# A change to a kernel

A Trainium2 kernel in raw Bass. Each change is traced through the code before it is run; then its result is given, and at the end why.

## The inputs

From the reference program:

~~~python
kernel_name = 'mk_rec_standalone_d1_rec_r8_79e6eb'
_drawn_inputs = setup_inputs
def setup_inputs(seed: int=0):
    np.random.seed(seed)
    _w = jnp.asarray
    def _rec_inputs():
        import jax
        import jax.numpy as jnp
        _rk = jax.random.key(seed)
        r_x = jax.random.randint(jax.random.fold_in(_rk, 1), (1024, 32), 0, 1000, jnp.int32)
        return r_x
    r_x = _rec_inputs()
    def _L0_rec_setup():
        import jax, jax.numpy as jnp
        import numpy as np
        F = 32
        V = 1000
        D = 64
        B = 1024
        P = F * (F - 1) // 2
        IN = F * D + P
        H1, H2, OUT = (1024, 512, 1000)
        key = jax.random.key(seed)
        ks = jax.random.split(key, 8)
        x = jax.random.randint(ks[0], (B, F), 0, V)
        emb_tables = jax.random.normal(ks[1], (F, V, D), dtype=jnp.float32) * 0.05
        W1 = jax.random.normal(ks[2], (IN, H1), dtype=jnp.float32) * (1.0 / np.sqrt(IN))
        b1 = jnp.zeros((H1,), dtype=jnp.float32)
        W2 = jax.random.normal(ks[3], (H1, H2), dtype=jnp.float32) * (1.0 / np.sqrt(H1))
        b2 = jnp.zeros((H2,), dtype=jnp.float32)
        W3 = jax.random.normal(ks[4], (H2, OUT), dtype=jnp.float32) * (1.0 / np.sqrt(H2))
        b3 = jnp.zeros((OUT,), dtype=jnp.float32)
        return {'x': x, 'emb_tables': emb_tables, 'W1': W1, 'b1': b1, 'W2': W2, 'b2': b2, 'W3': W3, 'b3': b3}
    _L0_rec_all = _L0_rec_setup()
    _L0_rec_in = {k: v for k, v in _L0_rec_all.items() if k in ('emb_tables', 'W1', 'b1', 'W2', 'b2', 'W3', 'b3')}
    del _L0_rec_all
    return {'r_x': r_x, 'L0_rec_emb_tables': _L0_rec_in['emb_tables'], 'L0_rec_W1': _L0_rec_in['W1'], 'L0_rec_b1': _L0_rec_in['b1'], 'L0_rec_W2': _L0_rec_in['W2'], 'L0_rec_b2': _L0_rec_in['b2'], 'L0_rec_W3': _L0_rec_in['W3'], 'L0_rec_b3': _L0_rec_in['b3']}
def setup_inputs(seed=0):
    import zlib
    import numpy as np
    out = dict(_drawn_inputs(seed))
    spreads = {'L0_rec_b1': (0.0, 0.384), 'L0_rec_b2': (0.0, 0.312), 'L0_rec_b3': (0.0, 0.1)}
    factors = {'L0_rec_emb_tables': 5.513, 'L0_rec_W1': 5.502}
    for name, (base, spread) in spreads.items():
        noise = np.random.default_rng([zlib.crc32(name.encode()), seed]).standard_normal(out[name].shape)
        drawn = base * np.exp(spread * noise) if base else spread * noise
        out[name] = jnp.asarray(drawn.astype(out[name].dtype))
    for name, factor in factors.items():
        out[name] = (out[name] * factor).astype(out[name].dtype)
    return out
~~~

## The kernel

This version passes the check below.

~~~python
import concourse.bass as bass
from concourse import mybir
from contextlib import ExitStack
P = 128
B, F, V, D = 1024, 32, 1000, 64
H1, H2, OUT = 1024, 512, 1000
NB = 256
BLOCKS = B // NB
BT = NB // P
KT = F * D // P
GT = 14
LOOKED_UP = ((12, 13, 14, 15),) + ((14, 15),) * (BLOCKS - 1)
GATHERED = tuple((KT - len(tiles)) // 2 for tiles in LOOKED_UP)
VC = 8
HOTS = 2
QB = NB // 4
GROUPS = QB // 16
CROSS = 4
HO = OUT // 2
RAWS = 4
RING = 4
XRING = 16
AHEAD = 3
LOADS_AHEAD = 6
def schedule():
    def emb(n, *tiles):
        for k in tiles:
            yield ("emb", n, k)
    def l2(n, k):
        yield ("l2", n, k)
        if k % 2 == 1:
            yield ("h2", n, k // 2)
    def l3(n, k):
        if n >= 0:
            yield ("l3", n, k)
            if k % 2 == 1:
                yield ("out", n, k // 2)
    def first_block():
        yield ("ones", 0, 0)
        yield ("ones", 0, 1)
        for k in range(4):
            yield ("look", 0, 12 + k)
            yield ("tr", 0, k)
            if k < 3:
                yield ("ones", 0, 2 * k + 2)
            yield from emb(0, 12 + k)
            if k < 3:
                yield ("ones", 0, 2 * k + 3)
            yield from emb(0, k)
        yield ("tr", 0, 4)
        yield from emb(0, 4, 6)
        yield ("tr", 0, 5)
        yield from emb(0, 5)
    def later_block(n):
        yield from emb(n, 14)
        yield ("th", n - 1, 0)
        yield ("th", n - 1, 1)
        yield from emb(n, 0)
        yield ("th", n - 1, 2)
        yield ("tr", n, 1)
        yield from emb(n, 1)
        yield ("th", n - 1, 3)
        yield ("ones", n, 2)
        yield from l2(n - 1, 0)
        yield ("tr", n, 2)
        yield ("ones", n, 3)
        yield from emb(n, 2)
        yield from l2(n - 1, 1)
        yield ("look", n, 15)
        yield from emb(n, 3)
        yield from l2(n - 1, 2)
        yield ("tr", n, 3)
        yield from emb(n, 4)
        yield from l2(n - 1, 3)
        yield ("tr", n, 4)
        yield from emb(n, 15)
        yield from l3(n - 1, 0)
        yield ("tr", n, 5)
        yield from emb(n, 5)
        yield from l3(n - 1, 1)
        yield ("tr", n, 6)
        yield from emb(n, 6, 7)
    def products(n):
        more = n + 1 < BLOCKS
        yield ("gram", n)
        yield from emb(n, *((7, 8) if n == 0 else (8,)))
        if more:
            yield ("ones", n + 1, 0)
        yield from emb(n, 9)
        if more:
            yield ("ones", n + 1, 1)
        yield from emb(n, 10)
        yield ("move", n)
        yield from l3(n - 1, 2)
        yield from emb(n, 11)
        if n > 0:
            yield from emb(n, 12)
        yield ("pairs", n)
        if more:
            yield ("look", n + 1, 14)
        if n > 0:
            yield from emb(n, 13)
        if more:
            yield ("tr", n + 1, 0)
        for k in range(CROSS):
            yield ("pair", n, k)
        yield ("h1", n)
        if not more:
            yield ("th", n, 0)
            yield ("th", n, 1)
        yield from l3(n - 1, 3)
        if not more:
            yield ("th", n, 2)
            yield ("th", n, 3)
    yield from first_block()
    for n in range(BLOCKS):
        if n > 0:
            yield from later_block(n)
        yield from products(n)
    for k in range(4):
        yield from l2(BLOCKS - 1, k)
    for k in range(4):
        yield from l3(BLOCKS - 1, k)
def released_by(n, m):
    if n == 0:
        return None
    if m == 0:
        return ("gram", 0) if n == 1 else ("l2", n - 2, 3)
    done = (("emb", 0, 11), ("pair", 0, 0), ("pair", 0, 3), ("emb", 1, 14), ("l2", 0, 0), ("look", 1, 15)) if n == 1 else \
        (("gram", n - 1), ("emb", n - 1, 11), ("pair", n - 1, 0), ("emb", n, 14), ("l2", n - 1, 0), ("look", n, 15))
    return done[m - 1]
def recsys_kernel(nc, x, xt, tables, w1, w2, b2, w3, b3, ident_in, out):
    fp32, fp32r, i32 = mybir.dt.float32, mybir.dt.float32r, mybir.dt.int32
    ALU = mybir.AluOpType
    ACT = mybir.ActivationFunctionType
    ITEMS = list(schedule())
    STEPS = [item for item in ITEMS if item[0] in ("emb", "pair", "l2", "l3", "look")]
    STEP = {item: u for u, item in enumerate(STEPS)}
    SLOTS = [item for item in ITEMS if item[0] in ("tr", "look", "th")]
    SLOT = {item: i for i, item in enumerate(SLOTS)}
    TR = {item: i for i, item in enumerate(item for item in ITEMS if item[0] == "tr")}
    LOOK = {item: i for i, item in enumerate(item for item in ITEMS if item[0] == "look")}
    READY = {item: i for i, item in enumerate(item for item in ITEMS if item[0] in ("tr", "look"))}
    TH = {item: i for i, item in enumerate(item for item in ITEMS if item[0] == "th")}
    LOOKED = list(LOOK)
    OUTS = [item for item in ITEMS if item[0] == "out"]
    def used_after(*item):
        return STEP[item] + 1
    def grams_before(*item):
        return sum(o[0] == "gram" for o in ITEMS[:ITEMS.index(item)])
    def slots_before(item):
        return sum(ITEMS.index(slot) < ITEMS.index(item) for slot in SLOTS)
    def outs_before(item):
        return sum(ITEMS.index(o) < ITEMS.index(item) for o in OUTS)
    gd = nc.dram_tensor("gram_scratch", [4 * F, F, QB], fp32, kind="Internal").ap()
    ctx = ExitStack()
    with ctx:
        def sb(name, shape, dt):
            return ctx.enter_context(nc.sbuf_tensor(name, shape, dt))
        def pb(name, shape, dt):
            return ctx.enter_context(nc.psum_tensor(name, shape, dt))
        def sem(name):
            return ctx.enter_context(nc.semaphore(name))
        xi = sb("xi", [P, BLOCKS * BT, F], i32)
        offs = sb("offs", [P, BLOCKS * BT, F], i32)
        idx = sb("idx", [P, BLOCKS * BT, F], i32)
        ident = sb("ident", [P, P], fp32)
        b2s = sb("b2s", [P, H2 // P], fp32)
        b3s = sb("b3s", [P, OUT], fp32)
        warm = sb("warm", [P, 1], fp32)
        vali = sb("vali", [P, VC], i32)
        vals = sb("vals", [P, VC], fp32)
        xb = sb("xb", [P, 2, 2, NB], i32)
        hot = sb("hot", [P, HOTS, VC, NB], fp32r)
        gap = sb("gap", [P, 256], i32)
        emb = sb("emb", [P, 2, GT, BT, 2 * D], fp32)
        xhi = sb("xhi", [P, XRING, NB], fp32r)
        xlo = sb("xlo", [P, XRING, NB], fp32r)
        z = sb("z", [P, P // 4, 4, F], fp32)
        dg = sb("dg", [P, F, QB], fp32)
        gc = sb("gc", [P, 4, CROSS, QB], fp32)
        gchi = sb("gchi", [P, CROSS, NB], fp32r)
        gclo = sb("gclo", [P, CROSS, NB], fp32r)
        h1hi = sb("h1hi", [P, H1 // P, NB], fp32r)
        h1lo = sb("h1lo", [P, H1 // P, NB], fp32r)
        h2f = sb("h2f", [P, H2 // P, NB], fp32)
        h2hi = sb("h2hi", [P, H2 // P, NB], fp32r)
        h2lo = sb("h2lo", [P, H2 // P, NB], fp32r)
        res = sb("res", [P, 2, HO], fp32)
        wraw = sb("wraw", [P, RAWS, H1], fp32)
        wsplit = sb("wsplit", [P, RING, 2 * H1], fp32r)
        h1p = pb("h1p", [P, 4, 512], fp32)
        misc = pb("misc", [P, 4, 512], fp32)
        l2p = misc[:, 2:4, :]
        h1s = dg.rearrange("p j q -> p (j q)").rearrange("p (t o) -> p t o", t=BT)
        s_const = sem("s_const")
        s_b3 = sem("s_b3")
        s_x = sem("s_x")
        s_offs = sem("s_offs")
        s_idx = sem("s_idx")
        s_vali = sem("s_vali")
        s_vals = sem("s_vals")
        s_xb = [sem(f"s_xb{i}") for i in range(2)]
        s_hot = sem("s_hot")
        s_gap = sem("s_gap")
        s_emb = [[sem(f"s_emb{i}_{m}") for m in range(GT // 2)] for i in range(2)]
        s_raw = [sem(f"s_raw{r}") for r in range(RAWS)]
        s_whi = sem("s_whi")
        s_wlo = sem("s_wlo")
        s_used = sem("s_used")
        s_t = sem("s_t")
        s_xlo = sem("s_xlo")
        s_xhi = sem("s_xhi")
        s_ztr = sem("s_ztr")
        s_lookhi = sem("s_lookhi")
        s_zlook = sem("s_zlook")
        s_gram = sem("s_gram")
        s_dga = sem("s_dga")
        s_dgv = sem("s_dgv")
        s_gdw = sem("s_gdw")
        s_gc = sem("s_gc")
        s_gcones = sem("s_gcones")
        s_gchi = sem("s_gchi")
        s_gclo = sem("s_gclo")
        s_h1p = sem("s_h1p")
        s_h1s = sem("s_h1s")
        s_th = sem("s_th")
        s_h1hi = sem("s_h1hi")
        s_h1lo = sem("s_h1lo")
        s_h2f = sem("s_h2f")
        s_h2hi = sem("s_h2hi")
        s_h2lo = sem("s_h2lo")
        s_l3 = sem("s_l3")
        s_biased = sem("s_biased")
        s_sig = sem("s_sig")
        s_out = [sem(f"s_out{j}") for j in range(2)]
        block = ctx.enter_context(nc.Block())
        def width(kind):
            return 2 * HO if kind == "l3" else H1
        def whi(slot, w=H1):
            return wsplit[:, slot, 0:w]
        def wlo(slot, w=H1):
            return wsplit[:, slot, H1:H1 + w]
        def table_part(slot, half):
            return wsplit[:, slot, :].rearrange("p (g h d) -> p g h d", h=2, d=D)[:, :, half, :]
        def table_raw(u):
            return wraw[:, u % RAWS, :].rearrange("p (g d) -> p g d", d=D)
        def chunk_in_dram(kind, n, k):
            if kind == "emb":
                return w1[k]
            if kind == "pair":
                return w1[KT + k]
            return w2[k] if kind == "l2" else w3[k]
        def two_tiles(m):
            return slice(2 * m, 2 * m + 2)
        def bank_of(*item):
            return misc[:, SLOT[item] % 2, :].rearrange("p (k b) -> p k b", k=2)
        def by_quad(n, m, odd, t):
            half = bank_of("tr", n, m)[D * odd:D * (odd + 1), :, P * t:P * (t + 1)]
            return half.rearrange("d k (c q) -> d c q k", c=4)
        def z_of(m, odd, t):
            at = KT * odd + 2 * m
            return z[D * t:D * (t + 1), :, :, at:at + 2].rearrange("d q c k -> d c q k")
        def quads(half, t):
            return half[:, P * t:P * (t + 1)].rearrange("d (c q) -> d c q", c=4)
        def z_of_tile(k, odd, t):
            return z[D * t:D * (t + 1), :, :, KT * odd + k].rearrange("d q c -> d c q")
        def gram_diagonal(g, c):
            banks = misc[F * c:F * (c + 1), 2 * (g % 2):2 * (g % 2) + 2, :]
            return banks.rearrange("p t (q j) -> p j t q", q=8)[:, F * (c % 2):F * (c % 2 + 1), :, :]
        def dg_of(g, c):
            return dg[F * c:F * (c + 1), :, :].rearrange("p j (t q) -> p j t q", t=BT)[:, :, :, 8 * g:8 * g + 8]
        @block.sync
        def _(sp):
            def load(u):
                if u >= len(STEPS):
                    return
                kind, n, k = STEPS[u]
                if u >= RAWS:
                    sp.wait_ge(s_wlo, u - RAWS + 1)
                if kind == "look":
                    src = bass.AP(tensor=tables.tensor, offset=2 * k * V * D,
                                  ap=[[VC * D, P], [V * D, 2], [1, VC * D]])
                    sp.dma_start(wraw[:, u % RAWS, :].rearrange("p (f e) -> p f e", f=2),
                                 src).then_inc(s_raw[u % RAWS], 16)
                else:
                    sp.dma_start(wraw[:, u % RAWS, 0:width(kind)],
                                 chunk_in_dram(kind, n, k)).then_inc(s_raw[u % RAWS], 16)
            def load_x(i):
                if i >= len(LOOKED):
                    return
                _, n, k = LOOKED[i]
                if i >= 2:
                    sp.wait_ge(s_hot, 2 * (i - 1))
                src = bass.AP(tensor=xt.tensor, offset=2 * k * B + n * NB, ap=[[0, P], [B, 2], [1, NB]])
                sp.dma_start(xb[:, i % 2, :, :], src).then_inc(s_xb[i % 2], 16)
            sp.dma_start(xi[:], x).then_inc(s_x, 16)
            load_x(0)
            load(0)
            load(1)
            sp.dma_start(ident[:], ident_in).then_inc(s_const, 16)
            load_x(1)
            load(2)
            sp.dma_start(b2s[:], b2).then_inc(s_const, 16)
            for u in range(3, LOADS_AHEAD):
                load(u)
            for kind, n, *k in ITEMS:
                if (kind, n, *k) in STEP:
                    load(STEP[kind, n, k[0]] + LOADS_AHEAD)
                if kind == "look":
                    load_x(LOOK[kind, n, k[0]] + 2)
                if kind == "gram":
                    if n > 0:
                        sp.wait_ge(s_gc, 128 * n)
                    sp.wait_ge(s_dga, GROUPS * (n + 1))
                    sp.wait_ge(s_dgv, GROUPS * (n + 1))
                    sp.dma_start(gd, dg[:]).then_inc(s_gdw, 16)
                    if n == 0:
                        sp.dma_start(b3s[:], bass.AP(tensor=b3.tensor, offset=0, ap=[[0, P], [1, OUT]])).then_inc(s_b3, 16)
                if kind == "move":
                    sp.wait_ge(s_gdw, 16 * (n + 1))
                    if n > 0:
                        sp.wait_ge(s_gclo, n)
                    else:
                        sp.wait_ge(s_gcones, 1)
                    for kk in range(4):
                        for first, rows in ((0, 16), (16, F - 17)):
                            src = bass.AP(tensor=gd.tensor, offset=(CROSS * kk + 1 + (F + 1) * first) * QB,
                                          ap=[[(F + 1) * QB, rows], [F * F * QB, 4], [1, CROSS * QB]])
                            at = F * kk + first
                            sp.dma_start(gc[at:at + rows, :, :, :].rearrange("i c s q -> i c (s q)"),
                                         src).then_inc(s_gc, 16)
                if kind == "out":
                    half = k[0]
                    for t in range(BT):
                        sp.wait_ge(s_sig, 4 * n + 2 * half + t + 1)
                        sp.dma_start(out[n * NB + P * t:n * NB + P * (t + 1), HO * half:HO * (half + 1)],
                                     res[:, t, :]).then_inc(s_out[t], 16)
            for j in range(2):
                sp.wait_ge(s_out[j], 32 * BLOCKS)
        @block.gpsimd
        def _(pool):
            nc.gpsimd.iota(offs[:], [[0, BLOCKS * BT], [V, F]], base=0, channel_multiplier=0).then_inc(s_offs, 1)
            nc.gpsimd.iota(vali[:], [[1, VC]], base=0, channel_multiplier=VC).then_inc(s_vali, 1)
            pool.wait_ge(s_vali, 1)
            nc.gpsimd.tensor_copy(vals[:], vali[:]).then_inc(s_vals, 1)
            gathers = [(n, k, t, f) for n in range(BLOCKS) for k in range(2 * GATHERED[n])
                       for t in range(BT) for f in range(2)]
            gaps = 0
            for g, (n, k, t, f) in enumerate(gathers):
                if (k % 2, t, f) == (0, 0, 0) and released_by(n, k // 2) is not None:
                    done = released_by(n, k // 2)
                    if done[0] == "gram":
                        pool.wait_ge(s_gram, GROUPS * (done[1] + 1))
                    else:
                        pool.wait_ge(s_used, used_after(*done))
                if n == 0 and g > 0 and g % 2 == 0:
                    gaps += 1
                    nc.gpsimd.iota(gap[:], [[1, 256]], base=0, channel_multiplier=0).then_inc(s_gap, 1)
                    pool.wait_ge(s_gap, gaps)
                m = k // 2
                if g == 0:
                    pool.wait_ge(s_idx, 1)
                if (n, k, t, f) == (1, 0, 0, 0):
                    pool.wait_ge(s_idx, 2)
                if n >= 2 and (k % 2, t, f) == (0, 0, 0) and ("tr", n - 2, m) in TR:
                    pool.wait_ge(s_t, TR["tr", n - 2, m] + 1)
                nc.gpsimd.indirect_dma_start(
                    emb[:, n % 2, k, t, f * D:(f + 1) * D], None, tables,
                    bass.IndirectOffsetOnAxis(ap=idx[:, BT * n + t, 2 * k + f:2 * k + f + 1], axis=0),
                ).then_inc(s_emb[n % 2][m], 16)
        @block.scalar
        def _(act):
            def weight_hi(u):
                if u >= len(STEPS):
                    return
                w = width(STEPS[u][0])
                act.wait_ge(s_raw[u % RAWS], 16 * (u // RAWS + 1))
                if u >= RING:
                    act.wait_ge(s_used, u - RING + 1)
                if STEPS[u][0] == "look":
                    nc.scalar.copy(table_part(u % RING, 0), table_raw(u)).then_inc(s_whi, 1)
                else:
                    nc.scalar.copy(whi(u % RING, w), wraw[:, u % RAWS, 0:w]).then_inc(s_whi, 1)
            def transposed_hi(n, m):
                act.wait_ge(s_t, TR["tr", n, m] + 1)
                nc.scalar.copy(xhi[:, two_tiles(m), :], bank_of("tr", n, m)).then_inc(s_xhi, 1)
            def transposed_by_quad(n, m):
                act.wait_ge(s_xlo, READY["tr", n, m] + 1)
                for odd in range(2):
                    for t in range(BT):
                        last = nc.scalar.copy(z_of(m, odd, t), by_quad(n, m, odd, t))
                last.then_inc(s_ztr, 1)
            def looked_up_hi(n, k):
                act.wait_ge(s_used, used_after("look", n, k))
                read = bank_of("look", n, k)
                for f in range(2):
                    nc.scalar.copy(xhi[D * f:D * (f + 1), k, :], read[0:D, f, :])
                nc.scalar.copy(xlo[0:D, k, :], read[D:P, 0, :]).then_inc(s_lookhi, 1)
            def gram_copies(n):
                for g in range(GROUPS):
                    act.wait_ge(s_gram, GROUPS * n + g + 1)
                    for c in range(2):
                        last = nc.scalar.copy(dg_of(g, c), gram_diagonal(g, c))
                    last.then_inc(s_dga, 1)
            def pairs_hi(n):
                act.wait_ge(s_gc, 128 * (n + 1))
                if n > 0:
                    act.wait_ge(s_used, used_after("pair", n - 1, CROSS - 1))
                nc.scalar.copy(gchi[:].rearrange("p s (t c q) -> p (s t) c q", t=BT, c=4),
                               gc[:].rearrange("p c s (t q) -> p (s t) c q", t=BT)).then_inc(s_gchi, 1)
            def h1_out(n):
                act.wait_ge(s_gdw, 16 * (n + 1))
                for half in range(2):
                    for t in range(BT):
                        if (half, t) == (1, BT - 1):
                            act.wait_ge(s_used, used_after("pair", n, CROSS - 1))
                        else:
                            act.wait_ge(s_h1p, 3 * n + 2 * half + t + 1)
                        nc.scalar.activation(h1s[:, t, 512 * half:512 * (half + 1)], h1p[:, 2 * half + t, :],
                                             ACT.Relu).then_inc(s_h1s, 1)
            def h1_hi(n, m):
                act.wait_ge(s_th, TH["th", n, m] + 1)
                nc.scalar.copy(h1hi[:, two_tiles(m), :], bank_of("th", n, m)).then_inc(s_h1hi, 1)
            def h2_out(n, bank):
                act.wait_ge(s_used, used_after("l2", n, 2 * bank + 1))
                if n > 0:
                    act.wait_ge(s_h2lo, 2 * n)
                for i in range(2):
                    j = 2 * bank + i
                    nc.scalar.activation(h2f[:, j, :], l2p[:, bank, NB * i:NB * (i + 1)], ACT.Relu,
                                         bias=b2s[:, j:j + 1]).then_inc(s_h2f, 1)
            def outputs(n, half):
                for t in range(BT):
                    act.wait_ge(s_biased, 4 * n + 2 * half + t + 1)
                    nc.scalar.activation(res[:, t, :], res[:, t, :], ACT.Sigmoid).then_inc(s_sig, 1)
            for u in range(AHEAD):
                weight_hi(u)
            act.wait_ge(s_const, 32)
            nc.scalar.activation(warm[:], b2s[:, 0:1], ACT.Sigmoid)
            to_quads = None
            for kind, n, *k in ITEMS:
                if (kind, n, *k) in STEP:
                    weight_hi(STEP[kind, n, k[0]] + AHEAD)
                    if to_quads is not None:
                        transposed_by_quad(*to_quads)
                        to_quads = None
                if kind == "look":
                    looked_up_hi(n, k[0])
                if kind == "tr":
                    transposed_hi(n, k[0])
                    to_quads = (n, k[0])
                if kind == "gram":
                    if n > 0:
                        act.wait_ge(s_gdw, 16 * n)
                    gram_copies(n)
                if kind == "pairs":
                    pairs_hi(n)
                if kind == "h1":
                    h1_out(n)
                if kind == "th":
                    h1_hi(n, k[0])
                if kind == "h2":
                    h2_out(n, k[0])
                if kind == "out":
                    outputs(n, k[0])
        @block.vector
        def _(dve):
            dve.wait_ge(s_x, 16)
            dve.wait_ge(s_offs, 1)
            nc.vector.tensor_tensor(idx[:, 0:BT, :], xi[:, 0:BT, :], offs[:, 0:BT, :], ALU.add).then_inc(s_idx, 1)
            nc.vector.tensor_tensor(idx[:, BT:, :], xi[:, BT:, :], offs[:, BT:, :], ALU.add).then_inc(s_idx, 1)
            def weight_lo(u):
                if u >= len(STEPS):
                    return
                w = width(STEPS[u][0])
                dve.wait_ge(s_whi, u + 1)
                for i in range(2):
                    part = slice(w // 2 * i, w // 2 * (i + 1))
                    if STEPS[u][0] == "look":
                        part = slice(VC * i, VC * (i + 1))
                        last = nc.vector.tensor_tensor(table_part(u % RING, 1)[:, part, :], table_raw(u)[:, part, :],
                                                       table_part(u % RING, 0)[:, part, :].bitcast(fp32), ALU.subtract)
                    else:
                        last = nc.vector.tensor_tensor(wlo(u % RING)[:, part], wraw[:, u % RAWS, part],
                                                       whi(u % RING)[:, part].bitcast(fp32), ALU.subtract)
                last.then_inc(s_wlo, 1)
            def transposed_lo(n, m):
                dve.wait_ge(s_xhi, TR["tr", n, m] + 1)
                nc.vector.tensor_tensor(xlo[:, two_tiles(m), :], bank_of("tr", n, m),
                                        xhi[:, two_tiles(m), :].bitcast(fp32), ALU.subtract).then_inc(s_xlo, 1)
            def looked_up_lo(n, k):
                read = bank_of("look", n, k)
                dve.wait_ge(s_lookhi, LOOK["look", n, k] + 1)
                nc.vector.tensor_copy(xlo[D:P, k, :], read[D:P, 1, :]).then_inc(s_xlo, 1)
                for t in range(BT):
                    nc.vector.tensor_tensor(z_of_tile(k, 0, t), quads(read[0:D, 0, :], t),
                                            quads(xlo[0:D, k, :].bitcast(fp32), t), ALU.add)
                    last = nc.vector.tensor_tensor(z_of_tile(k, 1, t), quads(read[D:P, 1, :], t),
                                                   quads(xhi[D:P, k, :].bitcast(fp32), t), ALU.add)
                last.then_inc(s_zlook, 1)
            def gram_copies(n):
                for g in range(GROUPS):
                    dve.wait_ge(s_gram, GROUPS * n + g + 1)
                    for c in range(2, 4):
                        last = nc.vector.tensor_copy(dg_of(g, c), gram_diagonal(g, c))
                    last.then_inc(s_dgv, 1)
            def pairs_lo(n):
                dve.wait_ge(s_gchi, n + 1)
                nc.vector.tensor_tensor(gclo[:].rearrange("p s (t c q) -> p (s t) c q", t=BT, c=4),
                                        gc[:].rearrange("p c s (t q) -> p (s t) c q", t=BT),
                                        gchi[:].bitcast(fp32).rearrange("p s (t c q) -> p (s t) c q", t=BT, c=4),
                                        ALU.subtract).then_inc(s_gclo, 1)
            def split(full, hi, lo, j, full_at, hi_sem, hi_at, lo_sem):
                two = slice(2 * j, 2 * j + 2)
                dve.wait_ge(*full_at)
                nc.vector.tensor_copy(hi[:, two, :], full[:, two, :]).then_inc(hi_sem, 1)
                dve.wait_ge(hi_sem, hi_at)
                nc.vector.tensor_tensor(lo[:, two, :], full[:, two, :], hi[:, two, :].bitcast(fp32),
                                        ALU.subtract).then_inc(lo_sem, 1)
            def h1_lo(n, m):
                dve.wait_ge(s_h1hi, TH["th", n, m] + 1)
                nc.vector.tensor_tensor(h1lo[:, two_tiles(m), :], bank_of("th", n, m),
                                        h1hi[:, two_tiles(m), :].bitcast(fp32), ALU.subtract).then_inc(s_h1lo, 1)
            def biased(n, half):
                if (n, half) == (0, 0):
                    dve.wait_ge(s_b3, 16)
                for t in range(BT):
                    if t == 0:
                        dve.wait_ge(s_l3, 2 * n + half + 1)
                    else:
                        dve.wait_ge(s_used, used_after("l3", n, 2 * half + 1))
                    if 2 * n + half > 0:
                        dve.wait_ge(s_out[t], 16 * (2 * n + half))
                    nc.vector.tensor_tensor(res[:, t, :], l2p[:, t, 0:HO], b3s[:, HO * half:HO * (half + 1)],
                                            ALU.add).then_inc(s_biased, 1)
            def h2_split(n, j):
                if n > 0:
                    dve.wait_ge(s_used, used_after("l3", n - 1, 3))
                split(h2f, h2hi, h2lo, j, (s_h2f, 4 * n + 2 * j + 2), s_h2hi, 2 * n + j + 1, s_h2lo)
            def compare(h):
                i, f = divmod(h, 2)
                dve.wait_ge(s_xb[i % 2], 16 * (i // 2 + 1))
                if h >= HOTS:
                    dve.wait_ge(s_used, used_after(*LOOKED[(h - HOTS) // 2]))
                for c in range(VC):
                    last = nc.vector.tensor_scalar(hot[:, h % HOTS, c, :], xb[:, i % 2, f, :],
                                                   vals[:, c:c + 1], None, ALU.is_equal)
                last.then_inc(s_hot, 1)
            dve.wait_ge(s_vals, 1)
            compare(0)
            weight_lo(0)
            compare(1)
            for u in range(1, AHEAD):
                weight_lo(u)
            for kind, n, *k in ITEMS:
                if (kind, n, *k) in STEP:
                    weight_lo(STEP[kind, n, k[0]] + AHEAD)
                if kind == "look":
                    looked_up_lo(n, k[0])
                if kind == "ones" and (n, k[0]) > (0, 1):
                    compare(2 * LOOK["look", n, LOOKED_UP[n][0]] + k[0])
                if kind == "tr":
                    transposed_lo(n, k[0])
                if (kind, n, *k) == ("tr", 0, 4):
                    nc.vector.memset(gc[:], 1.0).then_inc(s_gcones, 1)
                if kind == "gram":
                    if n > 0:
                        dve.wait_ge(s_gdw, 16 * n)
                    gram_copies(n)
                if kind == "pairs":
                    pairs_lo(n)
                if kind == "th":
                    h1_lo(n, k[0])
                if kind == "out":
                    biased(n, k[0])
                if kind == "h2":
                    h2_split(n, k[0])
        @block.tensor
        def _(pe):
            def three(dst, slot, cols, hi, lo, start, stop):
                nc.tensor.matmul(dst, whi(slot)[:, cols], hi, start=start, stop=False, skip_group_check=True)
                nc.tensor.matmul(dst, whi(slot)[:, cols], lo, start=False, stop=False, skip_group_check=True)
                return nc.tensor.matmul(dst, wlo(slot)[:, cols], hi, start=False, stop=stop,
                                        skip_group_check=True)
            def by_sample(dst, slot, cols, hi, lo, start, stop):
                nc.tensor.matmul(dst, hi, whi(slot)[:, cols], start=start, stop=False, skip_group_check=True)
                nc.tensor.matmul(dst, lo, whi(slot)[:, cols], start=False, stop=False, skip_group_check=True)
                return nc.tensor.matmul(dst, hi, wlo(slot)[:, cols], start=False, stop=stop, skip_group_check=True)
            def slot_free(i):
                if i >= 2:
                    last = SLOTS[i - 2]
                    if last in TR:
                        pe.wait_ge(s_ztr, TR[last] + 1)
                    elif last in LOOK:
                        pe.wait_ge(s_zlook, LOOK[last] + 1)
                    else:
                        pe.wait_ge(s_h1lo, TH[last] + 1)
                grams = grams_before(*SLOTS[i])
                if grams > 0 and i < slots_before(("gram", grams - 1)) + 2:
                    pe.wait_ge(s_dga, GROUPS * grams)
                    pe.wait_ge(s_dgv, GROUPS * grams)
            def results_transposed(n, m):
                i = SLOT["th", n, m]
                pe.wait_ge(s_h1s, 4 * n + 2 * (m // 2) + 2)
                slot_free(i)
                for k in range(2):
                    for t in range(BT):
                        last = nc.tensor.transpose(misc[:, i % 2, NB * k + P * t:NB * k + P * (t + 1)],
                                                   h1s[:, t, P * (2 * m + k):P * (2 * m + k + 1)], ident[:])
                last.then_inc(s_th, 1)
            def transposes(n, m):
                i = SLOT["tr", n, m]
                if (n, m) == (0, 0):
                    pe.wait_ge(s_const, 32)
                pe.wait_ge(s_emb[n % 2][m], 128 * sum(("tr", b, m) in TR for b in range(n % 2, n + 1, 2)))
                slot_free(i)
                for k in range(2):
                    for t in range(BT):
                        last = nc.tensor.transpose(misc[:, i % 2, NB * k + P * t:NB * k + P * (t + 1)],
                                                   emb[:, n % 2, 2 * m + k, t, :], ident[:])
                last.then_inc(s_t, 1)
            def look_up(n, k, slot):
                i, a = SLOT["look", n, k], LOOK["look", n, k]
                slot_free(i)
                for f in range(2):
                    pe.wait_ge(s_hot, 2 * a + f + 1)
                    for c in range(VC):
                        last = nc.tensor.matmul(misc[:, i % 2, NB * f:NB * (f + 1)],
                                                wsplit[:, slot, P * (VC * f + c):P * (VC * f + c + 1)],
                                                hot[:, (2 * a + f) % HOTS, c, :], start=(f, c) == (0, 0),
                                                stop=c == VC - 1, skip_group_check=True)
                return last
            def gram(n):
                before = SLOTS[:slots_before(("gram", n))]
                pe.wait_ge(s_ztr, sum(slot in TR for slot in before))
                pe.wait_ge(s_zlook, sum(slot in LOOK for slot in before))
                if n > 0:
                    pe.wait_ge(s_h1lo, sum(slot in TH for slot in before))
                if n > 0:
                    pe.wait_ge(s_biased, 2 * outs_before(("gram", n)))
                for g in range(GROUPS):
                    if g >= 2:
                        pe.wait_ge(s_dga, GROUPS * n + g - 1)
                        pe.wait_ge(s_dgv, GROUPS * n + g - 1)
                    for q in range(8):
                        for h in range(2):
                            for t in range(BT):
                                zq = z[D * t:D * (t + 1), 8 * g + q, 2 * h:2 * h + 2, :].rearrange("d c f -> d (c f)")
                                last = nc.tensor.matmul(misc[D * h:D * (h + 1), 2 * (g % 2) + t, D * q:D * (q + 1)],
                                                        zq, zq, start=True, stop=True)
                    last.then_inc(s_gram, 1)
            def layer1(kind, n, k, slot):
                if kind == "emb":
                    if k in LOOKED_UP[n]:
                        pe.wait_ge(s_xlo, READY["look", n, k] + 1)
                    else:
                        pe.wait_ge(s_xlo, READY["tr", n, k // 2] + 1)
                    hi, lo = xhi[:, k, :], xlo[:, k, :]
                else:
                    pe.wait_ge(s_gclo, n + 1)
                    hi, lo = gchi[:, k, :], gclo[:, k, :]
                first, final = (kind, k) == ("emb", LOOKED_UP[n][0]), (kind, k) == ("pair", CROSS - 1)
                for half in range(2):
                    for t in range(BT):
                        b = 2 * half + t
                        if first and n > 0:
                            pe.wait_ge(s_h1s, 4 * (n - 1) + b + 1)
                        tile = slice(P * t, P * (t + 1))
                        last = by_sample(h1p[:, b, :], slot, slice(512 * half, 512 * (half + 1)),
                                         hi[:, tile], lo[:, tile], first, final)
                        if final and b < 3:
                            last.then_inc(s_h1p, 1)
                return last
            def layer2(n, k, slot):
                bank, half = k // 2, k % 2
                if k == 0:
                    if n > 0:
                        pe.wait_ge(s_biased, 4 * n)
                    pe.wait_ge(s_dga, GROUPS * grams_before("l2", n, k))
                    pe.wait_ge(s_dgv, GROUPS * grams_before("l2", n, k))
                for c in range(4):
                    if bank == 0 and c % 2 == 0:
                        pe.wait_ge(s_h1lo, 4 * n + 2 * half + c // 2 + 1)
                    for i in range(2):
                        last = three(l2p[:, bank, NB * i:NB * (i + 1)], slot,
                                     slice(2 * P * c + P * i, 2 * P * c + P * (i + 1)),
                                     h1hi[:, 4 * half + c, :], h1lo[:, 4 * half + c, :],
                                     (half, c, i) == (0, 0, 0), (half, c) == (1, 3))
                return last
            def layer3(n, k, slot):
                half, rows = divmod(k, 2)
                if half == 0:
                    pe.wait_ge(s_h2lo, 2 * n + rows + 1)
                if k == 2:
                    pe.wait_ge(s_dga, GROUPS * grams_before("l3", n, k))
                    pe.wait_ge(s_dgv, GROUPS * grams_before("l3", n, k))
                for t in range(BT):
                    if (k, t) == (0, 1):
                        pe.wait_ge(s_h2f, 4 * n + 4)
                    if k == 2:
                        pe.wait_ge(s_biased, 4 * n + t + 1)
                    tile = slice(P * t, P * (t + 1))
                    for c in range(2):
                        last = by_sample(l2p[:, t, 0:HO], slot, slice(HO * c, HO * (c + 1)),
                                         h2hi[:, 2 * rows + c, tile], h2lo[:, 2 * rows + c, tile],
                                         (rows, c) == (0, 0), (rows, c) == (1, 1))
                    if (rows, t) == (1, 0):
                        last.then_inc(s_l3, 1)
                return last
            for kind, n, *k in ITEMS:
                if kind == "tr":
                    transposes(n, k[0])
                if kind == "th":
                    results_transposed(n, k[0])
                if kind == "gram":
                    gram(n)
                if (kind, n, *k) in STEP:
                    u = STEP[kind, n, k[0]]
                    pe.wait_ge(s_wlo, u + 1)
                    if kind in ("emb", "pair"):
                        last = layer1(kind, n, k[0], u % RING)
                    elif kind == "look":
                        last = look_up(n, k[0], u % RING)
                    elif kind == "l2":
                        last = layer2(n, k[0], u % RING)
                    else:
                        last = layer3(n, k[0], u % RING)
                    last.then_inc(s_used, 1)
def pair_rows():
    import numpy as np
    rows = np.full((CROSS, P), -1)
    for t in range(CROSS):
        for kk in range(4):
            shift = CROSS * kk + t + 1
            for i in range(F - 1):
                at = (i, i + shift) if i + shift < F else (i + shift - F, i + 1)
                a, b = sorted(2 * (j % KT) + j // KT for j in at)
                rows[t, F * kk + i] = F * D + a * F - a * (a + 1) // 2 + b - a - 1
    return rows
def kernel(r_x, L0_rec_emb_tables, L0_rec_W1, L0_rec_b1, L0_rec_W2, L0_rec_b2, L0_rec_W3, L0_rec_b3):
    import numpy as np
    import concourse.bacc as bacc
    from concourse import mybir as mb
    from concourse.bass_utils import run_bass_kernel_spmd
    w1_in = np.asarray(L0_rec_W1)
    rows = pair_rows()
    w_pair = np.zeros((CROSS * P, H1), w1_in.dtype)
    w_pair[rows.ravel() >= 0] = w1_in[rows[rows >= 0]]
    w_pair[F - 1] = np.asarray(L0_rec_b1)
    w1 = np.concatenate([w1_in[:F * D], w_pair]).reshape(KT + CROSS, P, H1)
    w2 = np.asarray(L0_rec_W2).reshape(2, 4, P, 2, 2 * P).transpose(3, 0, 2, 1, 4).reshape(4, P, 8 * P)
    w3 = np.asarray(L0_rec_W3).reshape(2, 2, P, 2, HO).transpose(3, 0, 2, 1, 4).reshape(4, P, 2 * HO)
    arrays = {
        "x": np.asarray(r_x).reshape(BLOCKS * BT, P, F).transpose(1, 0, 2),
        "xt": np.asarray(r_x).T,
        "tables": np.concatenate([np.asarray(L0_rec_emb_tables).reshape(F * V, D), np.zeros((VC * P - V, D), np.float32)]),
        "w1": w1,
        "w2": w2,
        "b2": np.asarray(L0_rec_b2).reshape(H2 // P, P).T,
        "w3": w3,
        "b3": np.asarray(L0_rec_b3),
        "ident": np.eye(P, dtype=np.float32),
    }
    nc = bacc.Bacc("TRN2", target_bir_lowering=False, num_devices=1)
    args = [nc.dram_tensor(k + "_dram", v.shape, mb.dt.from_np(v.dtype), kind="ExternalInput").ap()
            for k, v in arrays.items()]
    out = nc.dram_tensor("out_dram", (B, OUT), mb.dt.float32, kind="ExternalOutput").ap()
    recsys_kernel(nc, *args, out)
    r = run_bass_kernel_spmd(nc, [{k + "_dram": np.ascontiguousarray(v) for k, v in arrays.items()}], core_ids=[0])
    return np.asarray(r.results[0]["out_dram"])
~~~

## The check

Each version is built for the chip and then run in the instruction-level simulator with its race detector on. The run must end, and the outputs must be finite and agree with the reference within bounds. A version can fail by a data race, a semaphore race, a deadlock, NaN or inf, wrong values, a read of memory that it has not written, or a refusal by the build. The simulator fills memory that was never written with NaN and refuses most reads of bytes that still belong to an earlier tile. The race detector takes semaphore waits and drains, with what follows from them, as order. Queue order serves between TensorE's matmuls and transposes, except in the row-tile case below; on another engine it does not order a compute instruction's write after an earlier compute instruction's read, whatever the distance. It also counts as data races, when nothing orders them, two engines on one PSUM bank and 32-partition quadrant, reads included; two matmuls from different row tiles of one tiling mode into one bank and quadrant; and two Pool instructions in which different Q7 cores both read or both write the same 16 partitions, the cores being counted from each operand's start partition. A wait on an engine's compute instruction covers its earlier compute instructions. Most reads of SBUF or PSUM bytes last written under another tensor's name are refused, padding included.

## Change 1, to the kernel above

~~~diff
--- before.py
+++ after.py
@@ -9,10 +9,9 @@
 BT = NB // P
 KT = F * D // P
 GT = 14
-LOOKED_UP = ((12, 13, 14, 15),) + ((14, 15),) * (BLOCKS - 1)
-GATHERED = tuple((KT - len(tiles)) // 2 for tiles in LOOKED_UP)
+LOOKED_UP = ((11, 12, 13, 14, 15),) + ((14, 15),) * (BLOCKS - 1)
+GATHERED = tuple(KT - len(tiles) for tiles in LOOKED_UP)
 VC = 8
-HOTS = 2
 QB = NB // 4
 GROUPS = QB // 16
 CROSS = 4
@@ -37,18 +36,12 @@
                 yield ("out", n, k // 2)
     def first_block():
         yield ("ones", 0, 0)
-        yield ("ones", 0, 1)
-        for k in range(4):
-            yield ("look", 0, 12 + k)
+        for k in range(5):
+            yield ("look", 0, 11 + k)
             yield ("tr", 0, k)
-            if k < 3:
-                yield ("ones", 0, 2 * k + 2)
-            yield from emb(0, 12 + k)
-            if k < 3:
-                yield ("ones", 0, 2 * k + 3)
-            yield from emb(0, k)
-        yield ("tr", 0, 4)
-        yield from emb(0, 4, 6)
+            if k < 4:
+                yield ("ones", 0, k + 1)
+            yield from emb(0, 11 + k, k)
         yield ("tr", 0, 5)
         yield from emb(0, 5)
     def later_block(n):
@@ -60,10 +53,9 @@
         yield ("tr", n, 1)
         yield from emb(n, 1)
         yield ("th", n - 1, 3)
-        yield ("ones", n, 2)
+        yield ("ones", n, 1)
         yield from l2(n - 1, 0)
         yield ("tr", n, 2)
-        yield ("ones", n, 3)
         yield from emb(n, 2)
         yield from l2(n - 1, 1)
         yield ("look", n, 15)
@@ -83,18 +75,13 @@
     def products(n):
         more = n + 1 < BLOCKS
         yield ("gram", n)
-        yield from emb(n, *((7, 8) if n == 0 else (8,)))
+        yield from emb(n, *((6, 7) if n == 0 else (8,)))
         if more:
             yield ("ones", n + 1, 0)
-        yield from emb(n, 9)
-        if more:
-            yield ("ones", n + 1, 1)
-        yield from emb(n, 10)
+        yield from emb(n, *((8, 9) if n == 0 else (9, 10)))
         yield ("move", n)
         yield from l3(n - 1, 2)
-        yield from emb(n, 11)
-        if n > 0:
-            yield from emb(n, 12)
+        yield from emb(n, *((10,) if n == 0 else (11, 12)))
         yield ("pairs", n)
         if more:
             yield ("look", n + 1, 14)
@@ -126,7 +113,7 @@
         return None
     if m == 0:
         return ("gram", 0) if n == 1 else ("l2", n - 2, 3)
-    done = (("emb", 0, 11), ("pair", 0, 0), ("pair", 0, 3), ("emb", 1, 14), ("l2", 0, 0), ("look", 1, 15)) if n == 1 else \
+    done = (("emb", 0, 8), ("pair", 0, 0), ("pair", 0, 3), ("emb", 1, 14), ("l2", 0, 0), ("look", 1, 15)) if n == 1 else \
         (("gram", n - 1), ("emb", n - 1, 11), ("pair", n - 1, 0), ("emb", n, 14), ("l2", n - 1, 0), ("look", n, 15))
     return done[m - 1]
 def recsys_kernel(nc, x, xt, tables, w1, w2, b2, w3, b3, ident_in, out):
@@ -144,6 +131,8 @@
     TH = {item: i for i, item in enumerate(item for item in ITEMS if item[0] == "th")}
     LOOKED = list(LOOK)
     OUTS = [item for item in ITEMS if item[0] == "out"]
+    def tiles_in(n, m):
+        return min(2, GATHERED[n] - 2 * m)
     def used_after(*item):
         return STEP[item] + 1
     def grams_before(*item):
@@ -171,7 +160,7 @@
         vali = sb("vali", [P, VC], i32)
         vals = sb("vals", [P, VC], fp32)
         xb = sb("xb", [P, 2, 2, NB], i32)
-        hot = sb("hot", [P, HOTS, VC, NB], fp32r)
+        hot = sb("hot", [P, 2, VC, NB], fp32r)
         gap = sb("gap", [P, 256], i32)
         emb = sb("emb", [P, 2, GT, BT, 2 * D], fp32)
         xhi = sb("xhi", [P, XRING, NB], fp32r)
@@ -253,14 +242,16 @@
             return w2[k] if kind == "l2" else w3[k]
         def two_tiles(m):
             return slice(2 * m, 2 * m + 2)
+        def tiles_of(n, m):
+            return slice(2 * m, 2 * m + tiles_in(n, m))
         def bank_of(*item):
             return misc[:, SLOT[item] % 2, :].rearrange("p (k b) -> p k b", k=2)
         def by_quad(n, m, odd, t):
-            half = bank_of("tr", n, m)[D * odd:D * (odd + 1), :, P * t:P * (t + 1)]
+            half = bank_of("tr", n, m)[D * odd:D * (odd + 1), 0:tiles_in(n, m), P * t:P * (t + 1)]
             return half.rearrange("d k (c q) -> d c q k", c=4)
-        def z_of(m, odd, t):
+        def z_of(n, m, odd, t):
             at = KT * odd + 2 * m
-            return z[D * t:D * (t + 1), :, :, at:at + 2].rearrange("d q c k -> d c q k")
+            return z[D * t:D * (t + 1), :, :, at:at + tiles_in(n, m)].rearrange("d q c k -> d c q k")
         def quads(half, t):
             return half[:, P * t:P * (t + 1)].rearrange("d (c q) -> d c q", c=4)
         def z_of_tile(k, odd, t):
@@ -291,7 +282,7 @@
                     return
                 _, n, k = LOOKED[i]
                 if i >= 2:
-                    sp.wait_ge(s_hot, 2 * (i - 1))
+                    sp.wait_ge(s_hot, VC * (i - 1))
                 src = bass.AP(tensor=xt.tensor, offset=2 * k * B + n * NB, ap=[[0, P], [B, 2], [1, NB]])
                 sp.dma_start(xb[:, i % 2, :, :], src).then_inc(s_xb[i % 2], 16)
             sp.dma_start(xi[:], x).then_inc(s_x, 16)
@@ -344,7 +335,7 @@
             nc.gpsimd.iota(vali[:], [[1, VC]], base=0, channel_multiplier=VC).then_inc(s_vali, 1)
             pool.wait_ge(s_vali, 1)
             nc.gpsimd.tensor_copy(vals[:], vali[:]).then_inc(s_vals, 1)
-            gathers = [(n, k, t, f) for n in range(BLOCKS) for k in range(2 * GATHERED[n])
+            gathers = [(n, k, t, f) for n in range(BLOCKS) for k in range(GATHERED[n])
                        for t in range(BT) for f in range(2)]
             gaps = 0
             for g, (n, k, t, f) in enumerate(gathers):
@@ -384,12 +375,13 @@
                     nc.scalar.copy(whi(u % RING, w), wraw[:, u % RAWS, 0:w]).then_inc(s_whi, 1)
             def transposed_hi(n, m):
                 act.wait_ge(s_t, TR["tr", n, m] + 1)
-                nc.scalar.copy(xhi[:, two_tiles(m), :], bank_of("tr", n, m)).then_inc(s_xhi, 1)
+                nc.scalar.copy(xhi[:, tiles_of(n, m), :],
+                               bank_of("tr", n, m)[:, 0:tiles_in(n, m), :]).then_inc(s_xhi, 1)
             def transposed_by_quad(n, m):
                 act.wait_ge(s_xlo, READY["tr", n, m] + 1)
                 for odd in range(2):
                     for t in range(BT):
-                        last = nc.scalar.copy(z_of(m, odd, t), by_quad(n, m, odd, t))
+                        last = nc.scalar.copy(z_of(n, m, odd, t), by_quad(n, m, odd, t))
                 last.then_inc(s_ztr, 1)
             def looked_up_hi(n, k):
                 act.wait_ge(s_used, used_after("look", n, k))
@@ -487,8 +479,8 @@
                 last.then_inc(s_wlo, 1)
             def transposed_lo(n, m):
                 dve.wait_ge(s_xhi, TR["tr", n, m] + 1)
-                nc.vector.tensor_tensor(xlo[:, two_tiles(m), :], bank_of("tr", n, m),
-                                        xhi[:, two_tiles(m), :].bitcast(fp32), ALU.subtract).then_inc(s_xlo, 1)
+                nc.vector.tensor_tensor(xlo[:, tiles_of(n, m), :], bank_of("tr", n, m)[:, 0:tiles_in(n, m), :],
+                                        xhi[:, tiles_of(n, m), :].bitcast(fp32), ALU.subtract).then_inc(s_xlo, 1)
             def looked_up_lo(n, k):
                 read = bank_of("look", n, k)
                 dve.wait_ge(s_lookhi, LOOK["look", n, k] + 1)
@@ -538,28 +530,24 @@
                 if n > 0:
                     dve.wait_ge(s_used, used_after("l3", n - 1, 3))
                 split(h2f, h2hi, h2lo, j, (s_h2f, 4 * n + 2 * j + 2), s_h2hi, 2 * n + j + 1, s_h2lo)
-            def compare(h):
-                i, f = divmod(h, 2)
+            def compare(i):
                 dve.wait_ge(s_xb[i % 2], 16 * (i // 2 + 1))
-                if h >= HOTS:
-                    dve.wait_ge(s_used, used_after(*LOOKED[(h - HOTS) // 2]))
+                if i > 0:
+                    dve.wait_ge(s_used, used_after(*LOOKED[i - 1]))
                 for c in range(VC):
-                    last = nc.vector.tensor_scalar(hot[:, h % HOTS, c, :], xb[:, i % 2, f, :],
-                                                   vals[:, c:c + 1], None, ALU.is_equal)
-                last.then_inc(s_hot, 1)
+                    nc.vector.tensor_scalar(hot[:, :, c, :], xb[:, i % 2, :, :],
+                                            vals[:, c:c + 1], None, ALU.is_equal).then_inc(s_hot, 1)
             dve.wait_ge(s_vals, 1)
             compare(0)
-            weight_lo(0)
-            compare(1)
-            for u in range(1, AHEAD):
+            for u in range(AHEAD):
                 weight_lo(u)
             for kind, n, *k in ITEMS:
                 if (kind, n, *k) in STEP:
                     weight_lo(STEP[kind, n, k[0]] + AHEAD)
                 if kind == "look":
                     looked_up_lo(n, k[0])
-                if kind == "ones" and (n, k[0]) > (0, 1):
-                    compare(2 * LOOK["look", n, LOOKED_UP[n][0]] + k[0])
+                if kind == "ones" and (n, k[0]) > (0, 0):
+                    compare(LOOK["look", n, LOOKED_UP[n][k[0]]])
                 if kind == "tr":
                     transposed_lo(n, k[0])
                 if (kind, n, *k) == ("tr", 0, 4):
@@ -613,9 +601,9 @@
                 i = SLOT["tr", n, m]
                 if (n, m) == (0, 0):
                     pe.wait_ge(s_const, 32)
-                pe.wait_ge(s_emb[n % 2][m], 128 * sum(("tr", b, m) in TR for b in range(n % 2, n + 1, 2)))
+                pe.wait_ge(s_emb[n % 2][m], 64 * sum(tiles_in(b, m) for b in range(n % 2, n + 1, 2) if ("tr", b, m) in TR))
                 slot_free(i)
-                for k in range(2):
+                for k in range(tiles_in(n, m)):
                     for t in range(BT):
                         last = nc.tensor.transpose(misc[:, i % 2, NB * k + P * t:NB * k + P * (t + 1)],
                                                    emb[:, n % 2, 2 * m + k, t, :], ident[:])
@@ -623,12 +611,12 @@
             def look_up(n, k, slot):
                 i, a = SLOT["look", n, k], LOOK["look", n, k]
                 slot_free(i)
-                for f in range(2):
-                    pe.wait_ge(s_hot, 2 * a + f + 1)
-                    for c in range(VC):
+                for c in range(VC):
+                    pe.wait_ge(s_hot, VC * a + c + 1)
+                    for f in range(2):
                         last = nc.tensor.matmul(misc[:, i % 2, NB * f:NB * (f + 1)],
                                                 wsplit[:, slot, P * (VC * f + c):P * (VC * f + c + 1)],
-                                                hot[:, (2 * a + f) % HOTS, c, :], start=(f, c) == (0, 0),
+                                                hot[:, f, c, :], start=(f, c) == (0, 0),
                                                 stop=c == VC - 1, skip_group_check=True)
                 return last
             def gram(n):
~~~

### Trace

1. The diff, hunk by hunk.
 - Constants: `LOOKED_UP[0]` becomes (11..15). `GATHERED` becomes tile counts (11, 14, 14, 14). `HOTS` is removed.
 - `first_block`: five look/tr rounds with one `ones` each, then tr 5.
 - `later_block`: one `ones` instead of two.
 - `products`: block 0's `emb` items and the `ones` are redistributed.
 - `released_by`: (1,1) now names `("emb", 0, 8)`.
 - New helpers: `tiles_in`, `tiles_of`, `z_of(n, ...)`, and a narrowed `by_quad`.
 - `hot`: same shape, with its first index now f. `s_hot` counts VC per lookup, and the SP wait in `load_x` follows.
 - Gathers run over `GATHERED[n]` tiles.
 - ACT and DVE transposed copies are narrowed.
 - `compare(i)` handles both features per instruction.
 - PE: the `s_emb` target is 64 per tile, transposes cover `tiles_in` tiles, and `look_up` has c outside f.

2. Does the schedule still cover each tile once? Block 0 yields emb 11,0,12,1,13,2,14,3,15,4, then 5; `products(0)` yields 6,7,8,9,10. That is all sixteen. For n>0 the order is 14,0,1,2,3,4,15,5,6,7, then 8,9,10,11,12,13: sixteen again. `first` in `layer1` is `("emb", LOOKED_UP[n][0])`, which is emb 11 in block 0 and indeed its first step, and 14 later. So the accumulation start falls on the first matmul into each h1p bank.

3. The half tile pair. Block 0 has tr 0..5, and `tiles_in(0,5)` = min(2, 11-10) = 1.
 - PE writes columns 0..255 of the bank only.
 - ACT copies `bank_of(...)[:, 0:1, :]` to `xhi[:, 10:11, :]`, DVE subtracts the same slice, and `by_quad` takes `0:1` into `z[..., 10:11]` and `z[..., 26:27]`. Shapes agree.
 - Does any reader touch the stale upper half? All three readers are narrowed. `xhi[:, 11]`, `xlo[:, 11]` and z rows 11 and 27 come from `look 11` and are not overwritten.

4. `s_emb` counts. Each tile has BT*2 = 4 gathers of 16, so 64.
 - tr(0,5) waits 64 on `s_emb[0][5]`, and tile 10's four gathers give exactly that.
 - tr(2,5) waits 64*(1+2) = 192, and 4+8 gathers give 192.
 - tr(2,6): `tiles_in(0,6)` would be -1, but `if ("tr", b, m) in TR` excludes block 0, leaving 128, which matches.
 - Can block 2's increments mix with block 0's? The gather of (2,10) waits `s_t` for tr(0,5), and PE issued that after its own 64. For m=6 there is no earlier gather.
 - Tile k=11 in block 2 passes after k=10's wait on the same queue, and its bytes were not gathered before.

5. Pool pacing. For block 1, m=1 waits `used_after("emb",0,8)`, a step that exists. Could PE need that data first? tr(1,1) comes in `later_block(1)`, after emb(1,14) and emb(1,0), far after emb(0,8). m=0 waits gram 0, which precedes tr(1,0). m=2 and m=3 wait pair(0,0) and pair(0,3), before tr(1,2) and tr(1,3). No circle.

6. `hot` reuse. `compare(i)` writes both halves for one lookup. Is the previous lookup still reading? `dve.wait_ge(s_used, used_after(*LOOKED[i - 1]))` holds the first write until all 16 matmuls of lookup i-1 have finished. The operands are `hot[:, :, c, :]` and `xb[:, i % 2, :, :]`, each [128, 2, 256], with an fp32 [P,1] scalar as before.

7. `s_hot` values. Lookup 0 waits 1..8, lookup 1 waits 9..16, lookup 10 (the last: 5+2*3 = 11 lookups) waits 81..88. DVE is the only incrementer, in order, and it posts 88. Each wait for c covers the single instruction that writes both f halves of c.

8. `xb` reuse. `load_x(i)` waits `VC * (i - 1)`: i=2 waits 8 (compare 0 complete), i=10 waits 72 (compares 0..8). Buffer i%2 was last read by compare i-2, so its reads are over. `s_xb` targets for i=0,2,4 are 16,32,48, with one load per buffer outstanding.

9. Does a `ones` item choose the right lookup? `compare(LOOK["look", n, LOOKED_UP[n][k]])`: block 0 k=1..4 gives 1..4; `("ones",1,0)` gives 5; `("ones",1,1)` gives 6. Compare 0 is issued before the loop, and the filter `> (0, 0)` skips only that one.

10. Interleaved lookup matmuls. `start` is set at (f,c) = (0,0) only. The Trainium skill's PSUM page states that such a matmul clears the bits of the whole 2 KiB bank over the quadrants it writes, and here M=128 covers all four. Then (f=1,c=0) finds clear bits in columns 256..511 and overwrites. Later c accumulate in both halves. No second start clears the first group's partial sum.

11. Start-up liveness on slots and rings. Steps: look11=0, emb11=1, emb0=2, look12=3.
 - ACT at step 1 calls `weight_hi(4)`, waiting used >= 1, then `transposed_by_quad(0,0)`. DVE already ran `transposed_lo`, so this proceeds.
 - DVE runs `compare(1)` after tr 0, waiting used >= 1 from look 11: met.
 - SP at look12 calls `load(9)`, waiting wlo >= 6 (done at emb0), then `load_x(3)`, waiting `s_hot` >= 16 from `compare(1)`, earlier in DVE order.
 - PE look12 is slot 2 and waits `s_zlook` >= 1; tr1 is slot 3 and waits `s_ztr` >= 1. Both are met.

12. Slot parity. Eleven slots now precede gram 0 (it was ten), so later items move to the other bank. Is a bank hard-wired? `bank_of`, `transposes`, `look_up` and `results_transposed` all take i%2. Slot 10 (tr 5) is drained by ACT at emb(0,5), before gram 0, whose waits are 6 for `s_ztr` and 5 for `s_zlook`. Slots 11 and 12 are the two after gram 0, and `slots_before + 2` = 13 makes them wait `s_dga` and `s_dgv` = 4. Gram copies therefore end before either bank is rewritten, and tr/look/th readers stay chained ACT to DVE.

13. Block boundaries. `compare(5)` at `("ones",1,0)` waits look(0,15), long done. `compare(6)` waits look(1,14), which precedes it. tr(1,0) may overwrite xhi 0,1 only after `s_t`, which covers PE's earlier reads in emb(0,0) and emb(0,1). tr(1,5) rewrites xhi 10,11 after emb(0,10) and emb(0,11) likewise. The `gc` memset still keys on tr(0,4), which exists, before `move`.

14. Weighing. Total `hot` bytes do not change, and no new buffer appears. No fault was found on data order, counts or liveness. The riskiest new access is the whole-buffer rewrite of `hot`, now single buffered, closed by the `LOOKED[i - 1]` wait in `compare`. Next is the single-tile transpose with its 64-count, closed by `tiles_in` in every consumer. The forecast is that the version passes.

Verdict before the run: it passes the check (chance of passing: 90 in 100).

### Result

The version passed the check. It also gave the right result on a Trainium2 chip.

## Why change 1 passed

A near version deadlocked:

~~~text
DeadlockException: Deadlock detected!
simulate(): machine quiescent with 25 timeline(s) still parked — deadlock:
  core 0 I-106: parked on SemWait { wait: SyncWait { sync_type: semaphore, id: 139, ant_name: Some("s_dga"), wait_mode: sem_ge_imm, wait_value: Some(4), wait_reg: None }, receive_overhead_ns: 0 }
  core 0 I-1239: parked on SemWait { wait: SyncWait { sync_type: semaphore, id: 138, ant_name: Some("s_gram"), wait_mode: sem_ge_imm, wait_value: Some(1), wait_reg: None }, receive_overhead_ns: 8 }
[cut]
~~~

From that version to this one:

~~~diff
--- before.py
+++ after.py
@@ -44,4 +44,5 @@
             yield from emb(0, 11 + k, k)
         yield ("tr", 0, 5)
+        yield from emb(0, 5)
     def later_block(n):
         yield from emb(n, 14)
@@ -75,5 +76,5 @@
         more = n + 1 < BLOCKS
         yield ("gram", n)
-        yield from emb(n, *((5, 6, 7) if n == 0 else (8,)))
+        yield from emb(n, *((6, 7) if n == 0 else (8,)))
         if more:
             yield ("ones", n + 1, 0)
~~~

The fragile place is the end of `first_block`. On ACT, `transposed_by_quad` for a `tr` item is put off: `to_quads` is flushed only at the next item found in `STEP`. `gram` is not such an item.

PE's `gram(0)` waits `s_ztr` for every `tr` before it: six, 0 to 5. ACT's own `gram` branch goes straight into `gram_copies`, which waits `s_gram` >= 1. So some step must stand between `("tr", 0, 5)` and `("gram", 0)`. `yield from emb(0, 5)` is that step: ACT reaches it, copies tr 5 into `z`, and raises `s_ztr` to 6.

The near version put emb 5 after the gram, in `(5, 6, 7)`. By the code, ACT then waits for `s_gram` with tr 5 still pending, and PE waits for `s_ztr` 6 with 5 posted. The message fits: I-1239 is parked on `s_gram` >= 1 (ACT or DVE; it does not say which), and I-106 on `s_dga` >= 4, likely SP before its `gd` write. PE's wait lies in the cut part.

The kernel before the change also ended `first_block` with `yield from emb(0, 5)`. The deciding rule comes from the code: each engine takes its items in order. The chip run was right too.

The trace in hindsight. The forecast was right. Step 12 decided it: "drained by ACT at emb(0,5), before gram 0, whose waits are 6 for `s_ztr`" names the very line the near version moved, though the circle through `to_quads` and `s_gram` is not spelled out. Step 14 ranks the `hot` rewrite as riskier.

One slip, in step 1: "five look/tr rounds with one `ones` each". By `if k < 4` only four rounds yield one; the fifth `ones` stands before the loop.

The recounted values in steps 4, 7, 8, 11 and 12 hold. The pass, in the simulator and on the chip, settles the doubts on liveness and values.

To carry over. When a schedule change moves items around a step that flushes deferred work, check that such a step still stands between the deferring item and any item whose consumer waits for that work while the same engine waits for the consumer.
